# Cross-attention with layer norms and top-two expert routing and feed-forward

A Trainium2 kernel in raw Bass, and a series of changes to it. Each change is traced through the code, then its result is given.

The kernel runs 32 batches of cross-attention as a software pipeline: in one iteration each engine works on several batches at different stages, over 12 slots, with the first and last iterations unrolled and the others in a hardware loop. Queries and keys are split into three bf16 parts and stacked by DMA into `q_stack` and `k_stack`, three batch slots each; rows 0 to 95 hold the parts, rows 96 to 124 zeros, and rows 125 to 127 ones in the keys and the parts of the negated row maxima in the queries. The input stays in `x_all`, loaded in four slices with one semaphore each, and the vector engine takes `bn_stats` of every batch for the first layer norm. The tensor engine computes projections, scores and values, the scalar engine the exponentials and normalisations, and the vector engine and GpSimd much of the remaining elementwise work. Within a block, engines and DMAs are ordered by explicit semaphore waits; the choice of experts and the feed-forward follow after the attention block.

## The inputs

The reference program's inputs, by name, type and shape:

~~~text
x: float32 [32, 100, 256]
ctx_1024: float32 [32, 361, 256]
L0_xattn_Wq: float32 [256, 256]
L0_xattn_bq: float32 [256]
L0_xattn_Wk: float32 [256, 256]
L0_xattn_bk: float32 [256]
L0_xattn_Wv: float32 [256, 256]
L0_xattn_bv: float32 [256]
L0_xattn_gamma: float32 [256]
L0_xattn_beta: float32 [256]
L0_ffn_ln_g: float32 [256]
L0_ffn_ln_b: float32 [256]
L0_ffn_rW: float32 [256, 8]
L0_ffn_rb: float32 [8]
L0_ffn_W1: float32 [8, 256, 512]
L0_ffn_b1: float32 [8, 512]
L0_ffn_W2: float32 [8, 512, 256]
L0_ffn_b2: float32 [8, 256]
~~~

## The kernel

This version passes the check below. Parts that the changes do not touch are left out, as marked.

~~~python
import concourse.bass as bass
from concourse import mybir
from contextlib import ExitStack
FP32 = mybir.dt.float32
BF16 = mybir.dt.bfloat16
I32 = mybir.dt.int32
U32 = mybir.dt.uint32
ALU = mybir.AluOpType
ACT = mybir.ActivationFunctionType
AXIS = mybir.AxisListType
B, Q, D = 32, 100, 256
KEYS = 361
H, DH = 16, 16
E, HF = 8, 512
EPS = 1e-5
KT = 3
KPAD = KT * 128
LAST = KEYS - 2 * 128
PROD = [0, 0, 0, 1, 1, 2]
QPART = [0, 1, 2, 0, 1, 0]
ROWS = 16 * len(PROD)
MROW = 125
QPAD = 128
G = 4
NG = G * KT
TINY = 1e-30
FIRST = 4
X_LOADS = [slice(0, FIRST), slice(FIRST, 12), slice(12, 22), slice(22, B)]
X_PER = {-1: 0, 0: 10, 1: 10}
X_PARTS = [slice(0, FIRST), slice(FIRST, 12), slice(12, B)]
SCORES_LAG, GUARD_LAG, VALUES_LAG = 4, 5, 7
NT = (2 * B * Q + E * 127) // 128
ROW = D + 2
CH = 16
class Batch:
    def __init__(self, turn, c):
        self.index = turn * 3 + c if c or isinstance(turn, int) else turn * 3
        self.slot = c % 3
        self.turn = turn + c // 3 if c // 3 else turn
        self.known = isinstance(turn, int)
    def valid(self):
        return not self.known or 0 <= self.index < B
class Tile:
    def __init__(self, turn, c):
        self.known = isinstance(turn, int)
        self.base, self.c = turn, c
        self.index = turn * 4 + c if c or self.known else turn * 4
        self.slot = c % 2
        self.ring = c % 4
        self.pair = turn * 2 + c // 2 if c // 2 or self.known else turn * 2
        self.turn = turn + c // 4 if c // 4 else turn
    def later(self, n):
        return Tile(self.base, self.c + n)
def after(eng, sem, value):
    if isinstance(value, int) and value <= 0:
        return
    eng.wait_ge(sem, value)
def lagging(turn, i, s, lag):
    return Batch(turn, i + (s - lag) // NG), (s - lag) % NG
# ... lines 60 to 62 left out
    with eng.Fori(first, last) as turn:
        for r in range(3):
            iteration(turn, r)
    for i in range(3 * last, 35):
        iteration(0, i)
def build(nc, x, ctx_t, wq_t, bq, wk_t, bk, wv_t, bv, gamma, beta, ln_g, ln_b, rw, rb, w1, b1, w2, b2,
          ident_d, route_c, sum_c, zscr, zf_d, odd_d, out):
    es = ExitStack()
    with es:
        def sem(name):
            return es.enter_context(nc.semaphore(name))
        def sb(stack, name, shape, dt=FP32):
            return stack.enter_context(nc.sbuf_tensor(name, shape, dt))
        def pb(stack, name, shape, dt=FP32):
            return stack.enter_context(nc.psum_tensor(name, shape, dt))
        x_all = sb(es, "x_all", [Q, B, D])
        logits = sb(es, "logits", [Q, B, E])
        rw_s = sb(es, "rw_s", [128, 2, E])
        rb_s = sb(es, "rb_s", [Q, E])
        w1_s = sb(es, "w1_s", [128, 2, E, HF])
        ident = sb(es, "ident", [128, 128])
        mean0 = sb(es, "mean0", [Q, B])
        rstd0 = sb(es, "rstd0", [Q, B])
        x_loaded = [sem(f"x_loaded{k}") for k in range(4)]
        k_const, q_const, v_const, tail_const = sem("k_const"), sem("q_const"), sem("v_const"), sem("tail_const")
        ones_loaded = sem("ones_loaded")
        stacks_zeroed, others_zeroed = sem("stacks_zeroed"), sem("others_zeroed")
        w1_loaded = sem("w1_loaded")
        x2_step = sem("x2_step")
        zeros_written = sem("zeros_written")
        memsets, pad_written, ones_written = sem("memsets"), sem("pad_written"), sem("ones_written")
        ln0_step = sem("ln0_step")
        stats0_done = sem("stats0_done")
        x2_stored = sem("x2_stored")
        wt = sb(es, "wt", [Q, 2, B])
        att = ExitStack()
        with att:
            stats0 = sb(att, "stats0", [Q, B, 6])
            ln0 = [sb(att, f"ln0_{k}", [Q, B]) for k in range(4)]
            ct = sb(att, "ct", [128, 3, 2, KPAD])
            wq_s = sb(att, "wq_s", [128, 2, D])
            wk_s = sb(att, "wk_s", [128, 2, D])
            wv_s = sb(att, "wv_s", [128, 2, D])
            bq_s = sb(att, "bq_s", [128, 2])
            bk_s = sb(att, "bk_s", [128, 2])
            bv_s = sb(att, "bv_s", [128, D])
            row_c = [sb(att, f"row_c{k}", [Q, D]) for k in range(4)]
            drow = sb(att, "drow", [Q, D])
            dt_s = sb(att, "dt_s", [128, 2, Q])
            q_part = sb(att, "q_part", [128, 3, 3, 2, QPAD], BF16)
            q_rest = sb(att, "q_rest", [128, 2, Q])
            k_part = sb(att, "k_part", [128, 3, 3, 2, KEYS], BF16)
            zero_rows = sb(att, "zero_rows", [MROW - ROWS, 8 * QPAD], BF16)
            ones_row = sb(att, "ones_row", [128 - MROW, KEYS], BF16)
            k_rest = sb(att, "k_rest", [128, 2, KEYS])
            k_stack = sb(att, "k_stack", [128, 3, H, KEYS], BF16)
            q_stack = sb(att, "q_stack", [128, 3, H, QPAD], BF16)
            v_raw = sb(att, "v_raw", [128, KT * H, DH])
# ... lines 121 to 168 left out
            zf_stored = [sem(f"zf_stored{k}") for k in range(3)]
            norm_ready, rstd_ready, pool_step, zf_ready = sem("norm_ready"), sem("rstd_ready"), sem("pool_step"), sem("zf_ready")
            norm_ready_y, u_normalised, norm_ready_t = sem("norm_ready_y"), sem("u_normalised"), sem("norm_ready_t")
            POOL_STEPS = 3
            u_ready, nb_ready = sem("u_ready"), sem("nb_ready")
            rstd0_ready, nb0_ready, td_ready, xbeta_ready = sem("rstd0_ready"), sem("nb0_ready"), sem("td_ready"), sem("xbeta_ready")
            zft_done, zft_copied, logits_done, logits_ready = sem("zft_done"), sem("zft_copied"), sem("logits_done"), sem("logits_ready")
            M_STEPS = 2
            m_high_ready, m_mid_ready = sem("m_high_ready"), sem("m_mid_ready")
            ROW_SLOTS, h = [], 0
            for n in ROW_COUNTS:
                ROW_SLOTS.append(tuple(range(h, h + n)))
                h += n
            STACK_LOADS = 16 * len(PROD)
            Z_STEPS = 3
            blk = att.enter_context(nc.Block())
            @blk.sync
            def _(sp):
                sp.dma_start(wk_s[:], wk_t).then_inc(k_const, 16)
                sp.wait_ge(pad_written, 1)
                sp.dma_start(ct[:, 0, :, 0:KEYS], ctx_t[0]).then_inc(ctx_loaded[0], 16)
                sp.dma_start(bk_s[:], bk).then_inc(k_const, 16)
                sp.dma_start(ct[:, 1, :, 0:KEYS], ctx_t[1]).then_inc(ctx_loaded[1], 16)
                sp.dma_start(wv_s[:], wv_t).then_inc(v_const, 16)
                sp.dma_start(bv_s[:], bv.unsqueeze(0).broadcast_to([128, D])).then_inc(v_const, 16)
                sp.wait_ge(zeros_written, 1)
                def zero_keys(slots, done):
                    stack = k_stack[ROWS:MROW, slots].rearrange("r s h k -> r (s h k)").rearrange("r (a n) -> r a n", n=2 * KEYS)
                    sp.dma_start(stack, zero_rows[:, 0:2 * KEYS].unsqueeze(1).broadcast_to([MROW - ROWS, stack.shape[1], 2 * KEYS])).then_inc(done, 16)
                zero_keys(slice(0, 1), stacks_zeroed)
                sp.dma_start(q_stack[ROWS:MROW].rearrange("r s h k -> r (s h k)").rearrange("r (a n) -> r a n", n=8 * QPAD),
                             zero_rows[:, 0:8 * QPAD].unsqueeze(1).broadcast_to([MROW - ROWS, 3 * H // 8, 8 * QPAD])).then_inc(stacks_zeroed, 16)
                sp.dma_start(ct[:, 2, :, 0:KEYS], ctx_t[2]).then_inc(ctx_loaded[2], 16)
                sp.wait_ge(pad_written, 2)
                def later_loads():
                    zero_keys(slice(1, 3), others_zeroed)
                    sp.wait_ge(ones_written, 1)
                    sp.dma_start(k_stack[MROW:128].rearrange("r s h k -> r (s h) k"),
                                 ones_row[:].unsqueeze(1).broadcast_to([128 - MROW, 3 * H, KEYS])).then_inc(ones_loaded, 16)
                    for dst, src in zip(row_c, (gamma, beta, ln_g, ln_b)):
                        sp.dma_start(dst[:], src.unsqueeze(0).broadcast_to([Q, D])).then_inc(tail_const, 16)
                    sp.dma_start(rw_s[:], rw.rearrange("(c p) e -> p c e", p=128)).then_inc(tail_const, 16)
                    sp.dma_start(rb_s[:], rb.unsqueeze(0).broadcast_to([Q, E])).then_inc(tail_const, 16)
                def iteration(turn, i):
                    n, w, m, d, f = (Batch(turn, i + k) for k in (4, 2, 1, -1, -3))
                    if f.valid():
                        sp.wait_ge(zf_ready, f.index + 1)
                        sp.dma_start(zf_d[f.index, :, 0:D], zf_s[:, f.slot]).then_inc(zf_stored[f.slot], 16)
                        sp.wait_ge(x2_step, f.index + 1)
                        sp.dma_start(out[f.index], x_all[:, f.index]).then_inc(x2_stored, 16)
                    if n.known and i == -1:
                        later_loads()
                    def load_ctx():
                        after(sp, v_done, 2 * (n.index - 2))
                        sp.dma_start(ct[:, n.slot, :, 0:KEYS], ctx_t[n.index]).then_inc(ctx_loaded[n.slot], 16)
                    if n.valid() and not (n.known and n.index <= 3):
                        load_ctx()
                    if w.valid():
                        sp.wait_ge(low_ready, 2 * w.index + 1)
                        after(sp, s_t_done, NG * w.index - NG * 2)
                        for g, s in enumerate(PROD):
                            sp.dma_start(k_stack[g:ROWS:len(PROD), w.slot].rearrange("r h k -> r (h k)"),
                                         k_part[:, w.slot, s].rearrange("p t k -> p (t k)")).then_inc(k_stacked[w.slot], 16)
                        sp.wait_ge(low_ready, 2 * w.index + 2)
                        for g, s in enumerate(QPART):
                            sp.dma_start(q_stack[g:ROWS:len(PROD), w.slot].rearrange("r h k -> r (h k)"),
                                         q_part[:, w.slot, s].rearrange("p t k -> p (t k)")).then_inc(q_stacked[w.slot], 16)
                    if n.known and n.index == 3:
                        load_ctx()
                    if d.valid():
                        sp.wait_ge(z_step, Z_STEPS * d.index + Z_STEPS)
                        sp.dma_start(zscr[d.slot].rearrange("h q w -> q h w"), zn[:]).then_inc(z_stored[d.slot], 16)
                    if m.valid():
                        sp.wait_ge(m_step, M_STEPS * m.index + M_STEPS)
                        for s in range(3):
                            sp.dma_start(q_stack[MROW + s:MROW + s + 1, m.slot, :, 0:Q], m_part[:, s]).then_inc(m_stacked[m.slot], 16)
                    if d.valid():
                        sp.wait_ge(z_stored[d.slot], 16 * d.turn + 16)
                        rows = zscr[d.slot].rearrange("h q w -> (h q w)").rearrange("(r n) -> r n", n=D)
                        sp.dma_start(z_in[:, d.slot], rows).then_inc(z_loaded[d.slot], 16)
                    if d.known and i >= 35 - E:
                        e = i - (35 - E)
                        sp.dma_start(w1_s[:, :, e, :], w1[e].rearrange("(c p) f -> p c f", p=128)).then_inc(w1_loaded, 16)
# ... lines 252 to 255 left out
            def _(pool):
                nc.gpsimd.memset(zero_rows[:], 0.0).then_inc(zeros_written, 1)
                for n, (dst, fill) in enumerate(((half[:], -0.5), (v_aug[:, :, :, DH:32], 0.0), (v_aug[:, :, :, DH:DH + 1], 1.0))):
                    nc.gpsimd.memset(dst, fill).then_inc(memsets, 1)
                    pool.wait_ge(memsets, n + 1)
                g = nc.gpsimd
                def inverse_deviation_x(k):
                    pool.wait_ge(ln0_step, 8 * (k + 1))
                    g.tensor_tensor(rstd0[:, X_PARTS[k]], ln0[0][:, X_PARTS[k]], half[:].broadcast_to([Q, X_PARTS[k].stop - X_PARTS[k].start]), ALU.pow).then_inc(rstd0_ready, 1)
                inverse_deviation_x(0)
                def iteration(turn, i):
                    a, b, e = (Batch(turn, i + k) for k in (3, 1, -2))
                    if a.known and i == 2:
                        for k in range(4):
                            pool.wait_ge(x_loaded[k], 16)
                        pool.wait_ge(tail_const, 16 * 6)
                    def inverse_deviation(k):
                        pool.wait_ge(norm_ready, 6 * e.index + 2 * k + 2)
                        g.tensor_tensor(rstd[:], var[:], half[:], ALU.pow).then_inc(rstd_ready, 1)
                        pool.wait_ge(rstd_ready, 3 * e.index + k + 1)
                        g.tensor_tensor(nb[:], nmean[:], rstd[:], ALU.mult).then_inc(nb_ready, 1)
                    if e.valid():
                        pool.wait_ge(td_ready, e.index + 1)
                        pool.wait_ge(z_loaded[e.slot], 16 * e.turn + 16)
                        g.tensor_tensor(u[:], z_in[:, e.slot, :], td[:], ALU.add).then_inc(u_ready, 1)
                    if e.valid():
                        inverse_deviation(0)
                        g.tensor_tensor(xbeta[:], x_all[:, e.index, :], row_c[1][:], ALU.add).then_inc(xbeta_ready, 1)
                    if e.valid():
                        pool.wait_ge(norm_ready_y, e.index + 1)
                        g.tensor_tensor(y[:], y[:], row_c[0][:], ALU.mult).then_inc(pool_step, 1)
                        pool.wait_ge(xbeta_ready, e.index + 1)
                        pool.wait_ge(pool_step, POOL_STEPS * e.index + 1)
                        g.tensor_tensor(y[:], y[:], xbeta[:], ALU.add).then_inc(pool_step, 1)
                    if e.valid():
                        inverse_deviation(1)
                    if b.valid():
                        after(pool, pv_done, NG * (b.index - 2))
                        pool.wait_ge(v_neg_ready, 2 * b.index + 2)
                        g.tensor_tensor(v_aug[:, b.slot, :, 0:DH], v_pos[:], v_neg[:], ALU.add).then_inc(v_ready, 1)
                    if a.valid():
                        pool.wait_ge(km_ready, a.index + 1)
                        g.tensor_tensor(k_part[:, a.slot, 2], k_rest[:], k_part[:, a.slot, 1], ALU.subtract).then_inc(low_ready, 1)
                    if e.valid():
                        inverse_deviation(2)
                        g.tensor_tensor(x_all[:, e.index, :], y[:], u[:], ALU.add).then_inc(x2_step, 1)
                        pool.wait_ge(norm_ready_t, e.index + 1)
                        g.tensor_tensor(t1[:], t1[:], row_c[2][:], ALU.mult).then_inc(pool_step, 1)
                        pool.wait_ge(pool_step, POOL_STEPS * e.index + 3)
                        after(pool, zft_done, e.index - 2)
                        after(pool, zf_stored[e.slot], 16 * e.turn)
                        g.tensor_tensor(zf_s[:, e.slot], t1[:], row_c[3][:], ALU.add).then_inc(zf_ready, 1)
                    if a.valid():
                        pool.wait_ge(qm_ready, a.index + 1)
                        g.tensor_tensor(q_part[:, a.slot, 2, :, 0:Q], q_rest[:], q_part[:, a.slot, 1, :, 0:Q], ALU.subtract).then_inc(low_ready, 1)
                    if a.known and i in (-3, 1):
                        inverse_deviation_x({-3: 1, 1: 2}[i])
                pipeline(pool, iteration, first=2)
            @blk.tensor
            def _(pe):
                def project(b, item):
                    def earlier(n):
                        return min(b.index + n, B) if b.known else b.index + n
                    if item < 4:
# ... lines 320 to 324 left out
                        if c == 0:
# ... lines 326 to 329 left out
                            else:
                                after(pe, q_rest_ready, 2 * b.index)
                        last = nc.tensor.matmul(pj[1 - t][:, 0:KEYS], wk_s[:, c, t * 128:t * 128 + 128],
                                                ct[:, b.slot, c, 0:KEYS], start=(c == 0), stop=(c == 1))
                        if c == 1:
                            last.then_inc(k_done, 1)
# ... lines 336 to 344 left out
                        t = item - 5
                        if t == 0:
                            pe.wait_ge(dt_copied, b.index + 1)
                        for c in range(2):
                            last = nc.tensor.matmul(pj[0][:, t * Q:t * Q + Q], wq_s[:, c, t * 128:t * 128 + 128],
                                                    dt_s[:, c, :], start=(c == 0), stop=(c == 1))
                        if t == 1:
                            last.then_inc(q_done, 1)
                    else:
                        kt = item - 7
                        if b.known and b.index == 0:
                            pe.wait_ge(v_const, 32)
                        if kt == 0:
                            pe.wait_ge(k_rest_ready, 2 * earlier(2) - 1)
                        elif kt == 2:
                            pe.wait_ge(q_rest_ready, 2 * earlier(2))
                        bank = pj[1 - kt // 2]
                        for c in range(2):
                            last = nc.tensor.matmul(bank[:, kt % 2 * D:kt % 2 * D + D], ct[:, b.slot, c, kt * 128:kt * 128 + 128],
                                                    wv_s[:, c, :], start=(c == 0), stop=(c == 1))
                        if kt > 0:
                            last.then_inc(v_done, 1)
                def score_rows(b, h):
                    if h == 0:
                        pe.wait_ge(q_stacked[b.slot], STACK_LOADS * b.turn + STACK_LOADS)
                        pe.wait_ge(k_stacked[b.slot], STACK_LOADS * b.turn + STACK_LOADS)
                    if h == 0 and b.known and b.index == 0:
                        pe.wait_ge(stacks_zeroed, 32)
                    if h == 0 and b.known and b.index == 1:
                        pe.wait_ge(others_zeroed, 16)
                    after(pe, max_done, H * b.index + h - 1)
                    nc.tensor.matmul(s_row[h % 2][:, 0:KEYS], q_stack[0:MROW, b.slot, h, :],
                                     k_stack[0:MROW, b.slot, h, 0:KEYS], start=True, stop=True).then_inc(s_row_done, 1)
                def max_transposed(b, d):
                    pe.wait_ge(max_done, H * b.index + H)
                    if d.valid():
                        pe.wait_ge(z_step, Z_STEPS * (d.index + 1))
                    else:
                        after(pe, m_step, M_STEPS * b.index)
                    nc.tensor.transpose(tr[0:H, 0:Q], negmax[:], ident[0:Q, 0:Q]).then_inc(mt_done, 1)
                def scores(b, g):
                    if g == 0:
                        if b.known and b.index == 0:
                            pe.wait_ge(ones_loaded, 16)
                        pe.wait_ge(m_stacked[b.slot], 48 * b.turn + 48)
                    after(pe, exp_done, NG * b.index + g - 1)
                    kt = g % KT
                    n = LAST if kt == KT - 1 else 128
                    for j in range(4):
                        h = 4 * (g // KT) + j
                        last = nc.tensor.matmul(s_t[g % 2][0:n, j * Q:j * Q + Q], k_stack[:, b.slot, h, kt * 128:kt * 128 + n],
                                                q_stack[:, b.slot, h, 0:Q], start=True, stop=True)
                    last.then_inc(s_t_done, 1)
                def values(b, g):
                    if g == 0:
                        pe.wait_ge(v_ready, b.index + 1)
# ... lines 401 to 436 left out
                def iteration(turn, i):
                    a, b, c, d, f = (Batch(turn, i + k) for k in (3, 1, 0, -1, -3))
                    for s in range(NG):
                        n, g = lagging(turn, i, s, SCORES_LAG)
                        if n.valid():
                            scores(n, g)
                        heads = ROW_SLOTS[s] if b.valid() else ()
                        for h in heads:
                            score_rows(b, h)
                        for item in PROJECTIONS.get(s, ()):
                            r = b if item >= 7 else a
                            if r.valid():
                                project(r, item)
                        if d.valid() and s == Z_SLOTS[1]:
                            z_rows(d, c, f)
                        if f.valid() and s == F_SLOTS[0]:
                            zf_transposed(f, c, d)
                        if f.valid() and s == F_SLOTS[2]:
                            router(f)
                        n, g = lagging(turn, i, s, VALUES_LAG)
                        if n.valid():
                            values(n, g)
                        if b.valid() and s == MAX_SLOT:
                            max_transposed(b, d)
                pipeline(pe, iteration)
            @blk.scalar
            def _(act):
                def copy_parts(a, item):
# ... lines 465 to 474 left out
                    elif item < 4:
                        t = item - 2
                        act.wait_ge(k_done, 2 * a.index + 1 + t)
                        if t == 0:
                            after(act, k_stacked[a.slot], STACK_LOADS * a.turn)
                        nc.scalar.activation(k_part[:, a.slot, 0, t, :], pj[1 - t][:, 0:KEYS], ACT.Identity,
                                             bias=bk_s[:, t:t + 1]).then_inc(kh_ready, 1)
                    elif item == 4:
                        act.wait_ge(q_rest_ready, 2 * a.index + 2)
                        nc.scalar.activation(q_part[:, a.slot, 1, :, 0:Q], q_rest[:], ACT.Copy).then_inc(qm_ready, 1)
                    elif item == 5:
                        act.wait_ge(k_rest_ready, 2 * a.index + 2)
                        nc.scalar.activation(k_part[:, a.slot, 1], k_rest[:], ACT.Copy).then_inc(km_ready, 1)
                def normalised(b, dst, ready):
                    nc.scalar.activation(dst[:], x_all[:, b.index, :], ACT.Identity, bias=nb0[:, bass.ds(b.index, 1)],
                                         scale=rstd0[:, bass.ds(b.index, 1)]).then_inc(ready, 1)
                def apply_norm(b, nth):
                    act.wait_ge(nb_ready, 3 * b.index + nth + 1)
                    dst, src, ready = ((y, u, norm_ready_y), (u, y, u_normalised), (t1, u, norm_ready_t))[nth]
                    nc.scalar.activation(dst[:], src[:], ACT.Identity, bias=nb[:], scale=rstd[:]).then_inc(ready, 1)
                def exponentials(b, g):
                    act.wait_ge(s_t_done, NG * b.index + g + 1)
                    after(act, pv_done, NG * b.index + g - 3)
                    n = LAST if g % KT == KT - 1 else 128
                    nc.scalar.activation(p_t[0:n, g % 4, :], s_t[g % 2][0:n, 0:4 * Q], ACT.Exp).then_inc(exp_done, 1)
                xv = x.rearrange("b q d -> q b d")
                act.dma_start(x_all[:, X_LOADS[0], :], xv[:, X_LOADS[0], :]).then_inc(x_loaded[0], 16)
                act.dma_start(ident[:], ident_d).then_inc(q_const, 16)
                act.dma_start(wq_s[:], wq_t).then_inc(q_const, 16)
                act.dma_start(bq_s[:], bq).then_inc(q_const, 16)
                act.dma_start(x_all[:, X_LOADS[1], :], xv[:, X_LOADS[1], :]).then_inc(x_loaded[1], 16)
                act.wait_ge(k_const, 32)
                def iteration(turn, i):
                    a, b, d, e, f = (Batch(turn, i + k) for k in (3, 1, -1, -2, -3))
                    if a.known and i == -3:
                        act.wait_ge(q_const, 48)
                    if a.known and i in (1, 2):
                        act.wait_ge(nb0_ready, i + 1)
                    if a.known and i == -1:
                        for k in (2, 3):
                            act.dma_start(x_all[:, X_LOADS[k], :], xv[:, X_LOADS[k], :]).then_inc(x_loaded[k], 16)
                    for s in range(NG):
                        if a.valid() and s == (5 if a.known and a.index == 0 else X_SLOTS[0]):
                            if a.known and a.index == 0:
                                act.wait_ge(nb0_ready, 1)
                            normalised(a, drow, d_ready)
                        n, g = lagging(turn, i, s, SCORES_LAG)
                        if n.valid():
                            exponentials(n, g)
                        if d.valid() and s == Z_SLOTS[0]:
                            act.wait_ge(pv_done, NG * d.index + NG)
                            after(act, zrow_done, d.index)
                            nc.scalar.activation(zt_s[:], zt[:, 0:G * Q], ACT.Copy).then_inc(zt_copied, 1)
                        if f.valid() and s == F_SLOTS[1]:
                            act.wait_ge(zft_done, f.index + 1)
                            nc.scalar.activation(zft[:], tr[:, 0:2 * Q], ACT.Copy).then_inc(zft_copied, 1)
                        if a.valid():
                            for item in ACT_ITEMS.get(s, ()):
                                copy_parts(a, item)
                        if d.valid() and s == X_SLOTS[1]:
                            normalised(d, td, td_ready)
                        if e.valid() and s in NORM_SLOTS:
                            apply_norm(e, NORM_SLOTS.index(s))
                        if b.valid() and s == MAX_STEPS[0]:
                            act.wait_ge(mt_done, b.index + 1)
                            p = Batch(turn, i)
                            if p.valid():
                                act.wait_ge(m_stacked[p.slot], 48 * p.turn + 48)
                            nc.scalar.activation(m_part[:, 0], tr[0:H, 0:Q], ACT.Copy).then_inc(m_high_ready, 1)
                        if b.valid() and s == MAX_STEPS[2]:
                            act.wait_ge(m_step, M_STEPS * b.index + 1)
                            nc.scalar.activation(m_part[:, 1], m_rest[:], ACT.Copy).then_inc(m_mid_ready, 1)
                pipeline(act, iteration)
            @blk.vector
            def _(dve):
                v = nc.vector
                v.memset(ct[:, :, :, KEYS:KPAD], 0.0).then_inc(pad_written, 1)
                v.memset(ones_row[:], 1.0).then_inc(ones_written, 1)
                v.memset(q_part[:, :, :, :, Q:QPAD].rearrange("p a s t k -> p (a s t) k"), 0.0).then_inc(pad_written, 1)
# ... lines 554 to 558 left out
                def x_sums(batches):
                    for b in batches:
                        v.bn_stats(stats0[:, b, :], x_all[:, b, :]).then_inc(stats0_done, 1)
                def x_variance(k):
                    part = X_PARTS[k]
# ... lines 564 to 574 left out
                def x_offset(k):
                    part = X_PARTS[k]
                    dve.wait_ge(rstd0_ready, k + 1)
                    v.scalar_tensor_tensor(nb0[:, part], mean0[:, part], -1.0, rstd0[:, part], ALU.mult, ALU.mult).then_inc(nb0_ready, 1)
                dve.wait_ge(x_loaded[0], 16)
                x_sums(range(B)[X_LOADS[0]])
                def projections(a, item):
                    if item == 1:
# ... lines 583 to 587 left out
                    elif item < 4:
                        t = item - 2
                        dve.wait_ge(kh_ready, 2 * a.index + 1 + t)
                        after(dve, low_ready, 2 * a.index - 1)
                        v.scalar_tensor_tensor(k_rest[:, t], pj[1 - t][:, 0:KEYS], bk_s[:, t:t + 1], k_part[:, a.slot, 0, t, :],
                                               ALU.add, ALU.subtract).then_inc(k_rest_ready, 1)
                    elif item == 4:
                        dve.wait_ge(v_done, 2 * a.index + 1)
                        bias2 = bv_s[:, :].unsqueeze(1).broadcast_to([128, 2, D])
                        v.tensor_tensor(v_raw[:, 0:2 * H, :].rearrange("p (t h) d -> p t (h d)", t=2), pj[1][:, :].rearrange("p (t n) -> p t n", t=2),
                                        bias2, ALU.add).then_inc(v_biased, 1)
# ... lines 599 to 607 left out
                def row_max(b, h):
                    dve.wait_ge(s_row_done, H * b.index + h + 1)
                    if h == 0:
                        after(dve, mt_done, b.index)
                    v.tensor_reduce(negmax[:, h:h + 1], s_row[h % 2][0:Q, 0:KEYS], AXIS.X, ALU.max, negate=True).then_inc(max_done, 1)
                def max_rest(b):
                    dve.wait_ge(m_high_ready, b.index + 1)
                    v.tensor_tensor(m_rest[:], tr[0:H, 0:Q], m_part[:, 0], ALU.subtract).then_inc(m_step, 1)
                def max_low(b):
                    dve.wait_ge(m_mid_ready, b.index + 1)
                    v.tensor_tensor(m_part[:, 2], m_rest[:], m_part[:, 1], ALU.subtract).then_inc(m_step, 1)
# ... lines 619 to 623 left out
                def z_denominator(b):
                    dve.wait_ge(zrow_done, b.index + 1)
                    v.tensor_scalar(den[:], heads[:, :, DH], TINY, None, ALU.max).then_inc(z_step, 1)
                def z_reciprocal(b):
                    dve.wait_ge(z_step, Z_STEPS * b.index + 1)
                    v.reciprocal(rden[:], den[:]).then_inc(z_step, 1)
                def z_normalised(b):
                    dve.wait_ge(z_step, Z_STEPS * b.index + 2)
                    p = Batch(b.turn, b.slot - 1) if not b.known else Batch(0, b.index - 1)
                    if p.valid():
                        dve.wait_ge(z_stored[p.slot], 16 * p.turn + 16)
                    v.tensor_tensor(zn[:], heads[:, :, 0:DH], rden[:].unsqueeze(2).broadcast_to([Q, H, DH]),
                                    ALU.mult).then_inc(z_step, 1)
                def statistics(b, nth):
# ... lines 638 to 652 left out
                TAIL = 6
# ... lines 654 to 656 left out
                def iteration(turn, i):
                    a, b, d, e, f = (Batch(turn, i + k) for k in (3, 1, -1, -2, -3))
                    for s in range(NG):
                        n, g = lagging(turn, i, s, GUARD_LAG)
                        if n.valid():
                            guard(n, g)
                        nth = TAIL_SLOTS.index(s - 1) if e.valid() and s - 1 in TAIL_SLOTS[0:2] else None
                        if nth is not None:
                            aggregate(e, nth)
                        heads_now = ROW_SLOTS[s] if b.valid() else ()
                        for h in heads_now[:1]:
                            row_max(b, h)
                        if nth is not None:
                            mean_and_variance(e, nth)
                        for h in heads_now[1:]:
                            row_max(b, h)
                        if a.known and i == -3 and s == 5:
                            x_offset(0)
                        if a.known and i in (-1, 0, 1) and s < X_PER[i]:
                            b0 = 12 + sum(X_PER[j] for j in range(-1, i)) + s
                            for k in (2, 3):
                                if b0 == X_LOADS[k].start:
                                    dve.wait_ge(x_loaded[k], 16)
                            x_sums(range(b0, b0 + 1))
                        r = b if DVE_ITEMS.get(s, 0) >= 4 else a
                        if r.valid() and s in DVE_ITEMS:
                            projections(r, DVE_ITEMS[s])
                        if a.known and i == -3 and s == 4:
                            x_variance(0)
                        if e.valid() and s in TAIL_SLOTS:
                            statistics(e, TAIL_SLOTS.index(s))
                        if f.valid() and s == F_SLOTS[3]:
                            add_logits(f)
                        ends_here = e.valid() and s == TAIL_SLOTS[2]
                        if d.valid() and s == Z_SLOTS[2]:
                            z_denominator(d)
                        if ends_here:
                            aggregate(e, 2)
                        if d.valid() and s == Z_SLOTS[2]:
                            z_reciprocal(d)
                        if ends_here:
                            mean_and_variance(e, 2)
                        if d.valid() and s == Z_SLOTS[2]:
                            z_normalised(d)
                        if b.valid() and s == MAX_STEPS[1]:
                            max_rest(b)
                        if b.valid() and s == MAX_STEPS[3]:
                            max_low(b)
                    if a.known and i == -3:
                        dve.wait_ge(x_loaded[1], 16)
                        x_sums(range(B)[X_LOADS[1]])
                        x_variance(1)
                    if a.known and i == -2:
                        x_offset(1)
                    if a.known and i == 1:
                        x_variance(2)
                        x_offset(2)
                pipeline(dve, iteration)
        ffn = ExitStack()
        with ffn:
# ... lines 717 to 772 left out
            def _(sp):
# ... lines 774 to 777 left out
                sp.dma_start(b1_s[:], b1).then_inc(w2_loaded, 16)
                sp.dma_start(b2_s[:], b2.unsqueeze(0).broadcast_to([128, E, D])).then_inc(w2_loaded, 16)
                sp.wait_ge(zeros_ready, 1)
                sp.dma_start(odd_d.rearrange("b q d -> (b q d)").rearrange("(p r n) -> p r n", p=128, n=640),
                             zeros[:].unsqueeze(1).broadcast_to([128, B * Q * D // (128 * 640), 640])).then_inc(odd_zeroed, 16)
                sp.wait_ge(gates_ready, 2)
                sp.dma_start(zf_d[:, :, D:ROW].rearrange("b q c -> q b c"), wq2[:]).then_inc(gates_stored, 16)
# ... lines 785 to 815 left out
                def expert(k):
                    return pe.value_load(te_i[0:1, bass.ds(k.index, 1)], min_val=0, max_val=E - 1)
# ... lines 818 to 874 left out
            def _(pool):
                for m in range(2 * B // CH):
                    pool.wait_ge(tile_hot_ready, m + 1)
                    number = lanes[:, m * CH:m * CH + CH].unsqueeze(2).broadcast_to([Q, CH, NT])
                    nc.gpsimd.tensor_tensor(picked[:, m % 2, :, 0, :], tile_hot[:, m % 2], number, ALU.mult).then_inc(number_ready, 1)
                gathers = [pool.alloc_register(f"gathers{k}") for k in range(2)]
# ... lines 881 to 914 left out
            def _(dve):
# ... lines 916 to 921 left out
                def over_e(t):
                    return t.unsqueeze(2).broadcast_to([Q, B, E])
                v.memset(zeros[:], 0.0).then_inc(zeros_ready, 1)
                revb = rev.unsqueeze(1).broadcast_to([Q, B, E])
                step(v.tensor_reduce(col[0][:], logits[:], AXIS.X, ALU.max))
                step(v.tensor_tensor(big[1][:], logits[:], over_e(col[0][:]), ALU.subtract))
# ... lines 928 to 957 left out
                count = cum[at][:, 15 + B, :]
                step(v.tensor_tensor(over[:], count.unsqueeze(2).broadcast_to([Q, E, B]), steps.unsqueeze(1).broadcast_to([Q, E, B]), ALU.is_gt))
                step(v.tensor_reduce(ends[0][:, 4:], over[:], AXIS.X, ALU.add))
                en = 0
# ... lines 962 to 964 left out
                step(v.tensor_scalar(first[:], ends[en][:, 3:3 + E], 128.0, None, ALU.mult))
                step(v.tensor_tensor(past[:], lanes[:, 0:NT].unsqueeze(2).broadcast_to([Q, NT, E]),
                                     ends[en][:, 4:].unsqueeze(1).broadcast_to([Q, NT, E]), ALU.is_ge))
                step(v.tensor_reduce(te[:], past[:], AXIS.X, ALU.add))
                step(v.tensor_scalar(te_i[:], te[:], float(E - 1), None, ALU.min))
                step(v.tensor_tensor(big[1][:], cum[at][:, 15:15 + B, :], first[:].unsqueeze(1).broadcast_to([Q, B, E]), ALU.add))
                step(v.tensor_tensor(big[1][:].rearrange("q b e -> q (b e)"), p_r[0:Q, 0:B * E], big[1][:].rearrange("q b e -> q (b e)"), ALU.add))
                for c in range(2):
# ... lines 973 to 979 left out
                for m in range(2 * B // CH):
                    c, b0, h = m * CH // B, m * CH % B, m % 2
                    def part(t, w):
                        return t[:, c, b0:b0 + CH].unsqueeze(2).broadcast_to([Q, CH, w])
                    if m >= 2:
                        dve.wait_ge(picked_done, m - 1)
                    v.tensor_tensor(tile_hot[:, h], lanes[:, 0:NT].unsqueeze(1).broadcast_to([Q, CH, NT]), part(tile_of, NT), ALU.is_equal).then_inc(tile_hot_ready, 1)
                    v.tensor_tensor(lane_hot[:, h], lanes.unsqueeze(1).broadcast_to([Q, CH, 128]), part(lane, 128), ALU.is_equal).then_inc(lane_hot_ready, 1)
                dve.wait_ge(picked_done, 2 * B // CH)
                step(v.tensor_copy(idx_t[0][:], p_y[0][:, 0:NT]))
# ... lines 990 to 998 left out
                def to_gather(k):
                    v.tensor_scalar(idx_g[:, k.ring:k.ring + 1], idx_t[0][:, bass.ds(k.index, 1)], 0.0, None, ALU.add).then_inc(idx_g_ready, 1)
# ... lines 1001 to 1040 left out
TAIL_SLOTS = (2, 6, 9)
NORM_SLOTS = (4, 8, 11)
MAX_SLOT = 10
MAX_STEPS = (10, 10, 10, 11)
Z_SLOTS = (6, 8, 9)
F_SLOTS = (3, 4, 5, 6)
X_SLOTS = (0, 8)
PROJECTIONS = {0: (7,), 1: (8,), 2: (9,), 3: (0, 1), 4: (2, 3), 6: (4,), 7: (5,), 8: (6,)}
ACT_ITEMS = {3: (2,), 4: (3,), 6: (0, 5), 8: (1,), 10: (4,)}
DVE_ITEMS = {2: 4, 3: 5, 4: 2, 5: 3, 6: 6, 9: 1}
ROW_COUNTS = (0, 2, 2, 2, 2, 2, 2, 2, 2, 0, 0, 0)
def kernel(**inputs):
# ... lines 1053 to 1055 left out
    def lay(w):
        return np.ascontiguousarray(np.asarray(w).T.reshape(2, 128, D).transpose(1, 0, 2))
# ... lines 1058 to 1060 left out
    arrays = {
        "x": p["x"],
        "ctx_t": np.ascontiguousarray(ctx.transpose(0, 2, 1).reshape(B, 2, 128, KEYS).transpose(0, 2, 1, 3)),
        "wq_t": lay(p["xattn_Wq"][order]), "bq": p["xattn_bq"][order].reshape(2, 128).T,
        "wk_t": lay(p["xattn_Wk"][order]), "bk": p["xattn_bk"][order].reshape(2, 128).T,
# ... lines 1066 to 1070 left out
        "route_c": np.concatenate([np.tile(np.concatenate([np.arange(E, 0, -1), 128 * np.arange(B), np.arange(128)]), (Q, 1)),
# ... lines 1072 to 1075 left out
    args = {k: nc.dram_tensor("in_" + k, a.shape, mybir.dt.from_np(a.dtype), kind="ExternalInput").ap() for k, a in arrays.items()}
    args["zscr"] = nc.dram_tensor("zscr", [3, H, Q, DH], FP32, kind="Internal").ap()
    args["zf_d"] = nc.dram_tensor("zf_d", [B, Q, ROW], FP32, kind="Internal").ap()
    args["odd_d"] = nc.dram_tensor("odd_d", [B, Q, D], FP32, kind="Internal").ap()
    args["out"] = nc.dram_tensor("out_x", [B, Q, D], FP32, kind="ExternalOutput").ap()
# ... lines 1081 to 1084 left out
~~~

## The check

Each version is built for the chip and then run in the instruction-level simulator with its race detector on. The run must end, and the outputs must be finite and agree with the reference within bounds. A version can fail by a data race (a PSUM bank conflict among them), a semaphore race, a deadlock, NaN or inf, wrong values, a read of memory that it has not written, or a refusal by the build. The simulator fills memory that was never written with NaN and refuses most reads of bytes that still belong to an earlier tile.

## Change 1, to the kernel above

~~~diff
--- before.py
+++ after.py
@@ -370,8 +370,6 @@
                         pe.wait_ge(k_stacked[b.slot], STACK_LOADS * b.turn + STACK_LOADS)
                     if h == 0 and b.known and b.index == 0:
                         pe.wait_ge(stacks_zeroed, 32)
-                    if h == 0 and b.known and b.index == 1:
-                        pe.wait_ge(others_zeroed, 16)
                     after(pe, max_done, H * b.index + h - 1)
                     nc.tensor.matmul(s_row[h % 2][:, 0:KEYS], q_stack[0:MROW, b.slot, h, :],
                                      k_stack[0:MROW, b.slot, h, 0:KEYS], start=True, stop=True).then_inc(s_row_done, 1)
~~~

The change removes from `score_rows` the tensor engine's wait on `others_zeroed` before the first head of batch 1. Two things are to be checked: whether another wait orders the DMA of `zero_keys(slice(1, 3), others_zeroed)` before the matmuls that read `k_stack[0:MROW]` in slots 1 and 2, and whether the `k_stacked` and `ones_loaded` counts say anything about rows `ROWS:MROW` of those slots.

`zero_keys(slice(1, 3), others_zeroed)` writes rows 96 to 124, 29 partitions, so by the Trainium skill's page "DMA: Bandwidth & Descriptors" it runs on one SDMA engine, the lowest-numbered. Later in the same iteration -1 SP issues batch 1's six `k_stacked` loads, 16 rows against 128, on all 16 engines. The page says an increment lands only after every earlier write of its SDMA engine. `score_rows` still waits for `k_stacked[b.slot]` at 96, so the zeros of slots 1 and 2 have landed before their matmuls.

The `k_stacked` loads write rows 0 to 95 and the `ones_loaded` DMA rows 125 to 127. The `k_stacked` counts order the zeros through their SDMA engine, but neither count is a wait on `others_zeroed`. That semaphore still rises from 0 to 16, and the deleted `pe.wait_ge(others_zeroed, 16)` was the wait that consumed it.

The 16 increments now stay unawaited up to the end of the program, which is a semaphore race. Only the check's rule is broken: on a chip the matmuls would read zeros.

Verdict: it fails with a semaphore race.

Result: the version failed with a semaphore race.

~~~text
SemaphoreRace: The program ends on core 0 but no engine of the core is ordered after these semaphore increments. Wait for each on core 0 before the program ends (a plain Pool drain also waits for Pool's own DMAs):
  semaphore $110 others_zeroed: SP (I-78) (incremented it to 16)
~~~

## Change 2, to the kernel above

~~~diff
--- before.py
+++ after.py
@@ -26,7 +26,7 @@
 TINY = 1e-30
 FIRST = 4
 X_LOADS = [slice(0, FIRST), slice(FIRST, 12), slice(12, 22), slice(22, B)]
-X_PER = {-1: 0, 0: 10, 1: 10}
+X_PER = {-1: 10, 0: 5, 1: 5}
 X_PARTS = [slice(0, FIRST), slice(FIRST, 12), slice(12, B)]
 SCORES_LAG, GUARD_LAG, VALUES_LAG = 4, 5, 7
 NT = (2 * B * Q + E * 127) // 128
@@ -192,16 +192,13 @@
                 sp.dma_start(wv_s[:], wv_t).then_inc(v_const, 16)
                 sp.dma_start(bv_s[:], bv.unsqueeze(0).broadcast_to([128, D])).then_inc(v_const, 16)
                 sp.wait_ge(zeros_written, 1)
-                def zero_keys(slots, done):
-                    stack = k_stack[ROWS:MROW, slots].rearrange("r s h k -> r (s h k)").rearrange("r (a n) -> r a n", n=2 * KEYS)
-                    sp.dma_start(stack, zero_rows[:, 0:2 * KEYS].unsqueeze(1).broadcast_to([MROW - ROWS, stack.shape[1], 2 * KEYS])).then_inc(done, 16)
-                zero_keys(slice(0, 1), stacks_zeroed)
+                sp.dma_start(k_stack[ROWS:MROW].rearrange("r s h k -> r (s h k)").rearrange("r (a n) -> r a n", n=2 * KEYS),
+                             zero_rows[:, 0:2 * KEYS].unsqueeze(1).broadcast_to([MROW - ROWS, 3 * H // 2, 2 * KEYS])).then_inc(stacks_zeroed, 16)
                 sp.dma_start(q_stack[ROWS:MROW].rearrange("r s h k -> r (s h k)").rearrange("r (a n) -> r a n", n=8 * QPAD),
                              zero_rows[:, 0:8 * QPAD].unsqueeze(1).broadcast_to([MROW - ROWS, 3 * H // 8, 8 * QPAD])).then_inc(stacks_zeroed, 16)
                 sp.dma_start(ct[:, 2, :, 0:KEYS], ctx_t[2]).then_inc(ctx_loaded[2], 16)
                 sp.wait_ge(pad_written, 2)
                 def later_loads():
-                    zero_keys(slice(1, 3), others_zeroed)
                     sp.wait_ge(ones_written, 1)
                     sp.dma_start(k_stack[MROW:128].rearrange("r s h k -> r (s h) k"),
                                  ones_row[:].unsqueeze(1).broadcast_to([128 - MROW, 3 * H, KEYS])).then_inc(ones_loaded, 16)
@@ -370,8 +367,6 @@
                         pe.wait_ge(k_stacked[b.slot], STACK_LOADS * b.turn + STACK_LOADS)
                     if h == 0 and b.known and b.index == 0:
                         pe.wait_ge(stacks_zeroed, 32)
-                    if h == 0 and b.known and b.index == 1:
-                        pe.wait_ge(others_zeroed, 16)
                     after(pe, max_done, H * b.index + h - 1)
                     nc.tensor.matmul(s_row[h % 2][:, 0:KEYS], q_stack[0:MROW, b.slot, h, :],
                                      k_stack[0:MROW, b.slot, h, 0:KEYS], start=True, stop=True).then_inc(s_row_done, 1)
~~~

The change spreads the later `x_sums` calls over iterations -1, 0 and 1, and zeroes rows `ROWS:MROW` of all `k_stack` slots in one DMA counted on `stacks_zeroed`, dropping the `others_zeroed` wait. Two things are to be checked: whether the vector engine's wait on `x_loaded[2]` in iteration -1 can always be met, and whether `stacks_zeroed` at 32 covers every slot that `score_rows` later reads.

With 10, 5 and 5, `b0` runs 12 to 21, 22 to 26 and 27 to 31, so the wait on `x_loaded[2]` stands in slot 0 of the vector engine's iteration -1. The scalar engine issues that load at the top of its own iteration -1, before its slot loop. Its iterations -3 and -2 serve batches 0 and 1 as `a`; `b`, `d`, `e` and `f` are negative there. The vector engine's `projections` for those batches as `a` lie in its iterations -3 and -2, in slots 4, 5 and 9, ahead of the new wait. So the load depends on nothing behind that wait.

The `k_stack` fill has 24 blocks of 722 columns, 17,328, which is 3 x 16 x 361: all slots. It and the `q_stack` fill add 16 each, so 32 means that both have landed. The tensor engine waits for 32 at head 0 of batch 0, ahead of every matmul that reads `k_stack`. Later loads write key rows below 96 and from 125 up, so the zeros stay. `others_zeroed` is raised no more, so no count is left unawaited.

Verdict: it passes the check.

Result: the version passed the check.

## Change 3, on top of change 2

~~~diff
--- before.py
+++ after.py
@@ -497,7 +497,8 @@
                 act.dma_start(ident[:], ident_d).then_inc(q_const, 16)
                 act.dma_start(wq_s[:], wq_t).then_inc(q_const, 16)
                 act.dma_start(bq_s[:], bq).then_inc(q_const, 16)
-                act.dma_start(x_all[:, X_LOADS[1], :], xv[:, X_LOADS[1], :]).then_inc(x_loaded[1], 16)
+                for k in range(1, 4):
+                    act.dma_start(x_all[:, X_LOADS[k], :], xv[:, X_LOADS[k], :]).then_inc(x_loaded[k], 16)
                 act.wait_ge(k_const, 32)
                 def iteration(turn, i):
                     a, b, d, e, f = (Batch(turn, i + k) for k in (3, 1, -1, -2, -3))
@@ -505,9 +506,6 @@
                         act.wait_ge(q_const, 48)
                     if a.known and i in (1, 2):
                         act.wait_ge(nb0_ready, i + 1)
-                    if a.known and i == -1:
-                        for k in (2, 3):
-                            act.dma_start(x_all[:, X_LOADS[k], :], xv[:, X_LOADS[k], :]).then_inc(x_loaded[k], 16)
                     for s in range(NG):
                         if a.valid() and s == (5 if a.known and a.index == 0 else X_SLOTS[0]):
                             if a.known and a.index == 0:
~~~

The change moves the loads of `X_LOADS[2]` and `X_LOADS[3]` from the scalar engine's iteration -1 to its prologue, with `x_sums` reading them from iteration -1. Two things are to be checked: whether each `x_sums` call on `x_all[:, 12:B]` follows a wait on the semaphore of its slice, and whether `x_loaded[2]` and `x_loaded[3]` are each raised by one DMA alone.

`X_PER` is 10, 5, 5. In slot 0 of iteration -1 `b0` is 12, the start of `X_LOADS[2]`, and the vector engine waits for `x_loaded[2]` at 16 before that `x_sums`. Batches 13 to 21 follow in slots 1 to 9. In slot 0 of iteration 0 `b0` is 12 + 10 = 22, the start of `X_LOADS[3]`, with its own wait; batches 23 to 26 follow there and 27 to 31 in iteration 1. All 20 calls stand behind the wait of their slice in one in-order stream.

The prologue loop issues one DMA per `k` in 1, 2, 3, and the diff deletes the pair in iteration -1. Each semaphore gets 16 once, so 16 is the whole transfer and no write to the slice follows it from a load. The loads precede `act.wait_ge(k_const, 32)` and have no wait ahead of them.

`x_offset(2)` raises `nb0_ready` to 3 after the last `x_sums`, and the scalar engine waits for 3 at iteration 2, when `normalised` handles batch 5. GpSimd waits for all four loads at its iteration 2, before `xbeta` and `x2_step` touch `x_all`.

Verdict: it passes the check.

Result: the version passed the check.
